# A change to a kernel

A Trainium2 kernel in raw Bass. Each change is traced through the code before it is run; then its result is given, and at the end why.

## The inputs

From the reference program:

~~~python
kernel_name = 'mk_sandwich_d2_jaxref_r8_4a3301'
~~~

The reference program's inputs, by name, type and shape:

~~~text
L0_attn_x: float32 [2, 1024, 128]
L0_attn_Wq: float32 [512, 128]
L0_attn_Wk: float32 [512, 128]
L0_attn_Wv: float32 [1024, 128]
L0_ffn_gate_w: float32 [8, 128]
L0_ffn_w1: float32 [8, 128, 128]
L0_ffn_b1: float32 [8, 128]
L0_ffn_w2: float32 [8, 128, 128]
L0_ffn_b2: float32 [8, 128]
L0_ffn_w3: float32 [8, 128, 128]
L0_ffn_b3: float32 [8, 128]
L0_ffn_sw1: float32 [256, 128]
L0_ffn_sw2: float32 [256, 128]
L0_ffn_sw3: float32 [128, 256]
L1_attn_Wq: float32 [128, 128]
L1_attn_bq: float32 [128]
L1_attn_Wk: float32 [128, 128]
L1_attn_bk: float32 [128]
L1_attn_Wv: float32 [128, 128]
L1_attn_bv: float32 [128]
L1_attn_Wo: float32 [128, 128]
L1_attn_bo: float32 [128]
L1_ffn_wqkv: float32 [2, 128, 1536]
L1_ffn_q_scale: float32 [2, 64]
L1_ffn_k_scale: float32 [2, 64]
L1_ffn_wo: float32 [2, 512, 128]
L1_ffn_ln_g: float32 [2, 128]
L1_ffn_ln_b: float32 [2, 128]
L1_ffn_w1: float32 [2, 128, 682]
L1_ffn_b1: float32 [2, 682]
L1_ffn_w2: float32 [2, 341, 128]
L1_ffn_b2: float32 [2, 128]
~~~

## The kernel

This version passes the check below. Parts that the changes do not touch are left out, as marked.

~~~python
from contextlib import ExitStack
import concourse.bass as bass
from concourse import mybir
F32 = mybir.dt.float32
BF16 = mybir.dt.bfloat16
U32 = mybir.dt.uint32
U16 = mybir.dt.uint16
ALU = mybir.AluOpType
ACT = mybir.ActivationFunctionType
AX_X = mybir.AxisListType.X
P = 128
D = 128
BATCH, SEQ = 2, 1024
TOK = BATCH * SEQ
TILES = TOK // P
# ... lines 16 to 27 left out
DEPTH, H2, HD2, WIN = 2, 8, 64, 64
# ... lines 29 to 91 left out
SPREADS += [("ffn", l, b, g) for l in range(DEPTH) for b in range(BATCH) for g in range(HALF)]
# ... lines 93 to 113 left out
def build(nc, a, out):
    with ExitStack() as ctx:
# ... lines 116 to 119 left out
        x_sb = sb("x_sb", [P, TILES, D])
        xn = sb("xn", [P, TILES, D])
# ... lines 122 to 124 left out
        stats = sb("stats", [P, TILES, 6])
        mv = sb("mv", [P, TILES, 2])
        sd = sb("sd", [P, TILES])
        rstd = sb("rstd", [P, TILES])
        eps_c = sb("eps_c", [P, 1])
        tpre = sb("tpre", [P, 2])
        ps = ctx.enter_context(nc.psum_tensor("ps", [P, 8, CH], F32))
# ... lines 132 to 161 left out
        work2 = sb("work2", [P, DEPTH * 3 * INNER])
# ... lines 163 to 167 left out
        iota8 = sb("iota8", [P, TILES, E0])
# ... lines 169 to 175 left out
        gmax = sb("gmax", [P, TILES])
        gsum = sb("gsum", [P, TILES])
        top_i = sb("top_i", [P, TILES, E0], U32)
# ... lines 179 to 184 left out
        v_nat = sb("v_nat", [P, TILES, P])
# ... lines 186 to 209 left out
        w4qkv = work2[:, :].rearrange("p (l n) -> p l n", l=DEPTH)
        w4o = w0v[:, 0:4, :].rearrange("p s c -> p (s c)").rearrange("p (l n c) -> p l n c", l=DEPTH, c=P)
        b4 = sb("b4", [P, DEPTH, 9])
# ... lines 213 to 215 left out
        rot_c, at = carve(0, TILES, 2, HD2)
        rot_s, at = carve(at, TILES, 2, HD2)
# ... lines 218 to 220 left out
        hT, at = carve(at, WIN + TOK)
        gbuf, at = carve(at, 2, 3, CH)
        w4up, at = carve(at, DEPTH, 2 * HID)
        w4down, at = carve(at, DEPTH, 3, P)
        qk_scale, at = carve(at, DEPTH, 2, HD2)
# ... lines 226 to 242 left out
        d_va = pf[:, 5632:6656].rearrange("p (n c) -> p n c", n=2)
        d_vs = pf[:, 6656:7680].rearrange("p (n c) -> p n c", n=2)
# ... lines 245 to 333 left out
        s_c_pv = sem("s_c_pv")
        s_c_o = sem("s_c_o")
        s_c_back = sem("s_c_back")
        s_c_on = sem("s_c_on")
        s_c_onT = sem("s_c_onT")
        s_c_oT = sem("s_c_oT")
        s_c_bp = sem("s_c_bp")
        s_c_by = sem("s_c_by")
        s_c_y = sem("s_c_y")
        s_c_yc = sem("s_c_yc")
        s_ld_d = sem("s_ld_d")
        s_ld_r = sem("s_ld_r")
        s_d_qkp = sem("s_d_qkp")
        s_d_vp = sem("s_d_vp")
        s_d_m = sem("s_d_m")
        s_d_sq = sem("s_d_sq")
        s_d_ss = sem("s_d_ss")
        s_d_cl = sem("s_d_cl")
        s_d_rn = sem("s_d_rn")
        s_d_add = sem("s_d_add")
        s_d_kq = sem("s_d_kq")
        s_d_qkt = sem("s_d_qkt")
        s_d_qT = sem("s_d_qT")
        s_d_kT = sem("s_d_kT")
        s_d_v = sem("s_d_v")
        s_d_addk = sem("s_d_addk")
        s_d_vs = sem("s_d_vs")
        s_d_s = sem("s_d_s")
        s_d_nm = sem("s_d_nm")
        s_d_nm8 = sem("s_d_nm8")
        s_d_e = sem("s_d_e")
        s_d_rr = sem("s_d_rr")
        s_d_p = sem("s_d_p")
        s_d_pt = sem("s_d_pt")
        s_d_pT = sem("s_d_pT")
        s_d_pTa = sem("s_d_pTa")
        s_d_o = sem("s_d_o")
        s_d_oT = sem("s_d_oT")
        s_d_w = sem("s_d_w")
        s_d_z = sem("s_d_z")
        s_f_hT = sem("s_f_hT")
        s_d_hT = sem("s_d_hT")
        s_f_hp = sem("s_f_hp")
        s_f_xn = sem("s_f_xn")
        s_f_xp = sem("s_f_xp")
        s_f_yT = sem("s_f_yT")
        s_f_g = sem("s_f_g")
        s_f_a = sem("s_f_a")
        s_f_ge = sem("s_f_ge")
        s_f_u = sem("s_f_u")
        s_f_y = sem("s_f_y")
        s_f_z = sem("s_f_z")
# ... lines 386 to 391 stand in the diff
                sp.dma_start(x_sb[:, b * QT:(b + 1) * QT, :],
                             a["L0_attn_x"][b].rearrange("(t p) d -> p t d", p=P)).then_inc(s_ld_x[b], 16)
            load_x(0)
            sp.dma_start(ident[:, :], a["c_ident"]).then_inc(s_ld_w0, 16)
            sp.dma_start(wnat[:, 0:4, :], a["L0_attn_Wq"].rearrange("(n p) d -> p n d", p=P)).then_inc(s_ld_w0, 16)
            sp.dma_start(wnat[:, 4:8, :], a["L0_attn_Wk"].rearrange("(n p) d -> p n d", p=P)).then_inc(s_ld_w0, 16)
            sp.dma_start(wnat[:, 8:16, :], a["L0_attn_Wv"].rearrange("(n p) d -> p n d", p=P)).then_inc(s_ld_wv, 16)
            load_x(1)
            for i, w in enumerate(("L0_ffn_w1", "L0_ffn_w2", "L0_ffn_w3")):
                sp.dma_start(fnat[:, 8 * i:8 * i + 8, :], a[w].rearrange("e h d -> h e d")).then_inc(s_ld_f, 16)
            sp.dma_start(fnat[:, 24:26, :], a["L0_ffn_sw1"].rearrange("(n p) d -> p n d", p=P)).then_inc(s_ld_f, 16)
            sp.dma_start(fnat[:, 26:28, :], a["L0_ffn_sw2"].rearrange("(n p) d -> p n d", p=P)).then_inc(s_ld_f, 16)
            sp.dma_start(fnat[:, 28:30, :], a["L0_ffn_sw3"].rearrange("d (n i) -> d n i", n=2)).then_inc(s_ld_f, 16)
            for i, w in enumerate(("L0_ffn_gate_w", "L0_ffn_b1", "L0_ffn_b2", "L0_ffn_b3")):
                sp.dma_start(gnat[8 * i:8 * i + 8, :], a[w]).then_inc(s_ld_f, 16)
            sp.dma_start(sel_f[:, :, :, :], a["c_sel"]).then_inc(s_ld_f, 16)
            sp.dma_start(iota8[:, :, :], a["c_iota8"]).then_inc(s_ld_f, 16)
            for i, w in enumerate(("L1_attn_Wq", "L1_attn_Wk", "L1_attn_Wv", "L1_attn_Wo")):
                sp.dma_start(nat3[:, i, :], a[w]).then_inc(s_ld_c, 16)
            for i, w in enumerate(("L1_attn_bq", "L1_attn_bk")):
                for g in range(GROUPS):
                    r = 4 * HD1 * g
                    sp.dma_start(b3n[r:r + 4 * HD1, i:i + 1], a[w][r:r + 4 * HD1].rearrange("(j e) -> e j", j=4),
                                 allow_slow_non_contiguous=True).then_inc(s_ld_c, 16)
            sp.dma_start(b3n[:, 2:3], a["L1_attn_bv"].rearrange("(d o) -> d o", o=1)).then_inc(s_ld_c, 16)
            sp.dma_start(rel[:, :], a["c_rel"]).then_inc(s_ld_c, 16)
            sp.dma_start(c_mask[:, :].bitcast(U16), a["c_cmask"]).then_inc(s_ld_c, 16)
            sp.dma_start(b3o[:, :], a["L1_attn_bo"].rearrange("(d o) -> d o", o=1)).then_inc(s_ld_c, 16)
            def c_store(b):
                for w in range(2):
                    sp.wait_ge(s_c_r2, 2 * b + w + 1)
                    sp.dma_start(scr[w, :, b, :, :].rearrange("n p c -> p n c"), c_part[b][:, w, :, :])\
                      .then_inc(s_c_scr, 16)
            def c_stack(s):
                g, b, buf = s % GROUPS, s // GROUPS, s % 3
                heads = slice(4 * HD1 * g, 4 * HD1 * (g + 1))
                sp.dma_start(c_q2[buf][0:FAR, :, :].bitcast(U16), a["c_far"][0, g, 0:FAR]).then_inc(s_c_stack[buf], 16)
                sp.dma_start(c_k2[buf][0:FAR, :, :].bitcast(U16), a["c_far"][1, g, 0:FAR]).then_inc(s_c_stack[buf], 16)
                sp.dma_start(c_k2[buf][SHALLOW:DEEP, :, :].bitcast(U16), a["c_far"][1, g, FAR:FAR + 3])\
                  .then_inc(s_c_stack[buf], 16)
                for part, times in enumerate((3, 3, 2)):
                    r = FAR + 24 * part
                    q = scr[0, part, b, heads, :].rearrange("(e j) n -> e (j n)", j=4)
                    k = scr[1, 0:times, b, heads, :].rearrange("t (e j) n -> t e (j n)", j=4)
                    sp.dma_start(c_q2[buf][r:r + HD1 * times, :, :].rearrange("p j n -> p (j n)"),
                                 q.unsqueeze(0).to_broadcast([times, HD1, 4 * SEQ])).then_inc(s_c_stack[buf], 16)
                    sp.dma_start(c_k2[buf][r:r + HD1 * times, :, :].rearrange("p j n -> p (j n)"), k)\
                      .then_inc(s_c_stack[buf], 16)
            c_store(0)
            sp.wait_ge(s_c_scr, 32)
            c_stack(0)
            c_stack(1)
            for s in range(SEQS):
                sp.wait_ge(s_c_split, 4 * (s + 1))
                sp.dma_start(m_scr[s % 2].rearrange("n p c -> p n c"), c_np[:, :, :]).then_inc(s_c_mout, 16)
                sp.wait_ge(s_c_mout, 16 * (s + 1))
                sp.dma_start(c_q2[s % 3][SHALLOW:DEEP, :, :],
                             m_scr[s % 2].rearrange("n (j t) c -> n j (t c)", j=4)).then_inc(s_c_mrow, 16)
                if s == 0:
                    sp.wait_ge(s_e_x2, UNITS_B)
                    c_stack(2)
                    c_store(1)
                    sp.wait_ge(s_c_scr, 64)
                if 1 <= s and s + 2 < SEQS:
                    sp.wait_ge(s_c_turned, NPARTS * s)
                    c_stack(s + 2)
                if s == 1:
                    sp.wait_ge(s_ld_z, 1)
                    sp.dma_start(w4qkv[:, :, :], a["L1_ffn_wqkv"].rearrange("l d n -> d l n")).then_inc(s_ld_d, 16)
                    sp.dma_start(w4o, a["L1_ffn_wo"].rearrange("l (n p) d -> p l n d", p=P)).then_inc(s_ld_d, 16)
            sp.wait_ge(s_y2, 1)
            sp.dma_start(base_c, a["c_rotc"].rearrange("(t p) n d -> p t n d", p=P)).then_inc(s_ld_r, 16)
            sp.dma_start(base_s, a["c_rots"].rearrange("(t p) n d -> p t n d", p=P)).then_inc(s_ld_r, 16)
            sp.dma_start(mask_f, a["c_mask"]).then_inc(s_ld_r, 16)
            sp.dma_start(w4up[:, :, :], a["L1_ffn_w1"].rearrange("l d n -> d l n")).then_inc(s_ld_d, 16)
            for l in range(DEPTH):
                for m, (r, n) in enumerate(M1):
                    sp.dma_start(w4down[0:n, l, m, :], a["L1_ffn_w2"][l, r:r + n, :]).then_inc(s_ld_d, 16)
                    for part in range(2):
                        sp.dma_start(b4[0:n, l, 3 * part + m:3 * part + m + 1],
                                     a["L1_ffn_b1"][l, HID * part + r:HID * part + r + n]
                                     .rearrange("(d o) -> d o", o=1)).then_inc(s_ld_d, 16)
                for m, w in enumerate(("L1_ffn_b2", "L1_ffn_ln_g", "L1_ffn_ln_b")):
# ... lines 475 to 480 stand in the diff
                    sp.dma_start(out[b, g * CH:(g + 1) * CH].rearrange("(t p) d -> p t d", p=P),
# ... lines 482 to 489 stand in the diff
        def _(pe):
            def norm_in(k):
                for g in range(NCH):
                    pe.wait_ge(s_xn, NCH * k + g + 1)
                    for i in range(4):
                        ins = pe.transpose(ps[:, g, i * P:(i + 1) * P], xn[:, 4 * g + i, :], ident[:, :])
                    ins.then_inc(s_xTp, 1)
            def norm_out(k, src=yT):
                for g in range(NCH):
                    for i in range(4):
                        t = 4 * g + i
                        ins = pe.transpose(ps[:, g, i * P:(i + 1) * P], src[:, t * P:(t + 1) * P], ident[:, :])
                    ins.then_inc(s_yp, 1)
            def half_in(k, b, g, bank):
                pe.wait_ge(s_xn, group_no(k, b, g))
                for i in range(4):
                    ins = pe.transpose(ps[:, bank, i * P:(i + 1) * P], xn[:, QT * b + 4 * g + i, :], ident[:, :])
                ins.then_inc(s_xTp, 1)
            def half_out(k, b, g, bank, src=yT):
                for i in range(4):
                    t = QT * b + 4 * g + i
                    ins = pe.transpose(ps[:, bank, i * P:(i + 1) * P], src[:, t * P:(t + 1) * P], ident[:, :])
                ins.then_inc(s_yp, 1)
            def turn_w0(g):
                for i in range(4):
                    ins = pe.transpose(ps[:, 4 + g, i * P:(i + 1) * P], wnat[:, 4 * g + i, :], ident[:, :])
                ins.then_inc(s_w0p, 1)
            def turn_f(g):
                if g == 0:
                    pe.wait_ge(s_ld_f, 16 * 12)
                    pe.wait_ge(s_a_v1, 1)
                elif g == 7:
                    pe.wait_ge(s_ft, g)
                    pe.wait_ge(s_a_oadd, 4)
                else:
                    pe.wait_ge(s_ft, g)
                if g == 8:
                    ins = pe.transpose(ps[:, 7, 0:STRIP], gnat[:, :], ident[0:STRIP, 0:STRIP])
                else:
                    for i in range(min(4, 30 - 4 * g)):
                        ins = pe.transpose(ps[:, 7, i * P:(i + 1) * P], fnat[:, 4 * g + i, :], ident[:, :])
                ins.then_inc(s_fp, 1)
            def a_proj_q(m):
                b, p = m // PAIRS, m % PAIRS
                for n in range(2):
                    ins = pe.matmul(ps[:, n, :], w0q[:, p, :], xT[:, b * SEQ + n * CH:b * SEQ + (n + 1) * CH],
                                    start=True, stop=True)
                ins.then_inc(s_a_projq, 1)
            def a_proj_k(m):
                b, p = m // PAIRS, m % PAIRS
                for n in range(2):
                    ins = pe.matmul(ps[:, 2 + n, :], w0k[:, p, :], xT[:, b * SEQ + n * CH:b * SEQ + (n + 1) * CH],
# ... lines 542 to 950 left out
                    c_project(1, ((1, 1),))
                if u == 20:
                    c_project_v(1)
                if u == UNITS + 2:
                    pe.wait_ge(s_c_fl, 8)
                    pe.wait_ge(s_c_v, 4)
                if u % UNITS == 1 and 1 <= u // UNITS <= SEQS:
                    c_turn_max(u // UNITS - 1)
                for c in range(DONE[u], DONE[u + 1]):
                    c_turned(c)
                    kt = ended(c - 2)
                    if kt is not None:
                        c_weigh((c - 2) // NPARTS, kt)
                    if c >= NPARTS and c % NPARTS == 5:
                        c_turn_out(c // NPARTS - 1)
                    if c == NPARTS * (SEQS - 1) + 20:
                        c_join(0)
                        c_join(1)
            c_weigh(SEQS - 1, QT - 2)
            c_weigh(SEQS - 1, QT - 1)
            c_turn_out(SEQS - 1)
            c_join(2)
            c_join(3)
            pe.wait_ge(s_c_yc, NCH)
            norm_out(2)
            norm_in(3)
            pe.wait_ge(s_d_init, 1)
            def proj_qk(l, t):
                    n, par = TILES * l + t, t % 2
                    pe.wait_ge(s_d_hT, NCH * l + t // 4 + 1)
                    if exists(t, -1):
                        pe.wait_ge(s_d_m, n)
                        pe.wait_ge(s_d_sq, n)
                    for i in range(2):
                        ins = pe.matmul(ps[:, i, :], hT[:, WIN + t * P:WIN + (t + 1) * P], w4qkv[:, l, i * INNER:(i + 1) * INNER],
                                        start=True, stop=True)
                    ins.then_inc(s_d_qkp, 1)
            def step(l, t, piece=None):
                    n, par = TILES * l + t, t % 2
                    if exists(t, 0):
                        pe.wait_ge(s_d_kq, n + 1)
                        if exists(t, -2):
                            pe.wait_ge(s_d_pTa, n - 1)
                            pe.wait_ge(s_d_pT, n - 1)
                        for i in range(2 * 4):
                            ins = pe.transpose(ps[:, 4 + i // 4, (i % 4) * P:(i % 4 + 1) * P],
                                               d_kq[par][:, i * P:(i + 1) * P], ident[:, :])
                        ins.then_inc(s_d_qkt, 1)
                    if exists(t, 0):
                        if exists(t, -2):
                            pe.wait_ge(s_d_z, n - 1)
                        if exists(t, -1):
# ... lines 1003 to 1010 stand in the diff
                        for i in range(2):
# ... lines 1012 to 1017 stand in the diff
                            pe.matmul(o[0:WIN, 0:WIN], d_qT[r:r + HD2, m, 0:WIN], d_kT[r:r + HD2, par, m, 0:WIN],
                                      start=False, stop=False, skip_group_check=True)
                            pe.matmul(o[0:WIN, WIN:P], d_qT[r:r + HD2, m, 0:WIN], d_kT[r:r + HD2, 1 - par, m, WIN:P],
                                      start=False, stop=False, skip_group_check=True)
                            ins = pe.matmul(o[WIN:P, :], d_qT[r:r + HD2, m, WIN:P], d_kT[r:r + HD2, par, m, :],
                                            start=False, stop=True, skip_group_check=True)
                        ins.then_inc(s_d_s, 1)
                    if piece:
                        piece()
                    if exists(t, -1):
                        pe.wait_ge(s_d_p, n)
                        for h in range(H2):
                            ins = pe.transpose(ps[:, 4 + h // 4, (h % 4) * P:(h % 4 + 1) * P],
                                               d_p[:, 1 - par, h, :], ident[:, :])
                        ins.then_inc(s_d_pt, 1)
                    if exists(t, -2):
                        pe.wait_ge(s_d_oT, n - 1)
                        if exists(t, 0):
                            pe.wait_ge(s_d_v, n + 1)
                        elif t == TILES + 1:
                            pe.wait_ge(s_d_z, n - 1)
                        for m in range(4):
                            ins = pe.matmul(ps[:, 3, 0:P], w4o[:, l, m, :], d_o[:, par, m, :],
                                            start=(m == 0), stop=(m == 3))
                        ins.then_inc(s_d_w, 1)
                    if exists(t, 3):
                        proj_qk(l, t + 3)
# ... lines 1045 to 1052 stand in the diff
                        for h in range(H2):
                            r, m = HD2 * (h % 2), h // 2
                            for i, v in enumerate((d_vs, d_va)):
                                ins = pe.matmul(ps[r:r + HD2, 2, m * P + i * WIN:m * P + (i + 1) * WIN],
                                                v[:, 1 - par, h * HD2:(h + 1) * HD2],
                                                d_pT[:, 4 * (h % 2) + m, i * WIN:(i + 1) * WIN], start=True, stop=True,
                                                skip_group_check=True)
                        ins.then_inc(s_d_o, 1)
            def ffn_in(l, c, bank):
                pe.wait_ge(s_f_hT, NCH * l + c + 1)
                for i in range(4):
                    t = 4 * c + i
                    ins = pe.transpose(ps[:, bank, i * P:(i + 1) * P], hT[:, WIN + t * P:WIN + (t + 1) * P],
                                       ident[:, :])
                ins.then_inc(s_f_hp, 1)
            def ffn_turn(l, c, bank):
                pe.wait_ge(s_f_xn, NCH * l + c + 1)
                for i in range(4):
                    ins = pe.transpose(ps[:, bank, i * P:(i + 1) * P], xn[:, 4 * c + i, :], ident[:, :])
                ins.then_inc(s_f_xp, 1)
            def up(l, j):
                c, m = j // 3, j % 3
                r, n = M1[m]
                gate_bank, up_bank = ring(j)
                x = yT[:, c * CH:(c + 1) * CH]
                pe.wait_ge(s_f_yT, NCH * l + (c + 1 if j else 2))
                if j == 1:
                    pe.wait_ge(s_d_e, TILES * (l + 1))
                if j == 3:
                    pe.wait_ge(s_d_z, TILES * (l + 1) + 1)
                if j >= 4:
                    pe.wait_ge(s_f_u, 3 * NCH * l + j - 1)
                pe.matmul(ps[0:n, gate_bank, :], w4up[:, l, HID + r:HID + r + n], x, start=True, stop=True)\
                  .then_inc(s_f_g, 1)
                pe.matmul(ps[0:n, up_bank, :], w4up[:, l, r:r + n], x, start=True, stop=True).then_inc(s_f_a, 1)
            def down(l, c):
                for m, (r, n) in enumerate(M1):
                    pe.wait_ge(s_f_u, 3 * NCH * l + 3 * c + m + 1)
                    if m == 0 and c >= 2:
                        pe.wait_ge(s_f_z, NCH * l + c - 1)
                    ins = pe.matmul(ps[:, 6 + c % 2, :], w4down[0:n, l, m, :], gbuf[0:n, c % 2, m, :],
                                    start=(m == 0), stop=(m == 2))
                ins.then_inc(s_f_y, 1)
            def last_out(c):
                pe.wait_ge(s_f_z, NCH + c + 1)
                if c >= 2:
                    pe.wait_ge(s_yn, group_no(3, c // 2 - 1, c % 2))
                half_out(3, c // 2, c % 2, c % 2, xT)
            for l in range(DEPTH):
                last = l == DEPTH - 1
                if l == 0:
                    proj_qk(l, 0)
                    proj_qk(l, 1)
# ... lines 1106 to 1110 left out
                pe.wait_ge(s_d_m, TILES * (l + 1))
                pe.wait_ge(s_d_sq, TILES * (l + 1))
# ... lines 1113 to 1155 left out
        def _(dve):
            ch = Chain(dve, s_dve)
            def normalise_stats(n, src):
                for t in range(TILES):
                    ch.link(dve.bn_stats(stats[:, t, :], src(t)))
                ch.settle()
                for t in range(TILES):
# ... lines 1163 to 1166 left out
            def norm_in(k):
# ... lines 1168 to 1172 left out
                for t in range(TILES):
# ... lines 1174 to 1177 left out
            def norm_out(k):
# ... lines 1179 to 1183 left out
                for t in range(TILES):
# ... lines 1185 to 1289 left out
            def gate_part(b, r):
# ... lines 1291 to 1295 left out
                else:
                    dve.sem_inc(s_G, 1)
# ... lines 1298 to 1514 left out
            ch.link(dve.memset(d_vs[:, 0, :], 0.0))
            ch.link(dve.memset(d_kT[:, :, :, :], 0.0))
            dve.wait_ge(s_ld_r, 16 * 3)
            ch.link(dve.tensor_copy(mask_b, mask_f[:, 1:2, :].to_broadcast([P, TILES, P])))
            ch.settle()
            for b in range(BATCH):
                ch.link(dve.tensor_copy(mask_b[:, b * QT, :], mask_f[:, 0, :]))
            ch.settle()
            dve.wait_ge(s_ld_d, 16 * 31)
            dve.wait_ge(s_xT, NCH * 4)
            dve.sem_inc(s_d_z, 1)
            dve.sem_inc(s_d_init, 1)
            def shift(c, done):
                o, n = c * CH, 1 - c % 2
                dve.tensor_copy(hT[0:64, WIN + o:WIN + o + CH], xT[0:64, o:o + CH])
                dve.tensor_copy(hT[64:P, WIN + o + n:WIN + o + CH], xT[64:P, o + n - 1:o + CH - 1]).then_inc(done, 1)
            def tables(l, b):
                sc, t0 = qk_scale[:, l, :, :], b * QT
                for n in range(2):
                    ch.link(dve.tensor_tensor(rot_c[:, t0:t0 + QT, n, :], base_c[:, :, n, :],
                                              sc[:, n:n + 1, :].to_broadcast([P, QT, HD2]), ALU.mult))
                    for half in range(2):
                        d, e = 32 * half, 32 * (1 - half)
                        ch.link(dve.tensor_tensor(rot_s[:, t0:t0 + QT, n, d:d + 32], base_s[:, :, n, d:d + 32],
                                                  sc[:, n:n + 1, e:e + 32].to_broadcast([P, QT, 32]), ALU.mult))
            def rotate(l, t, between=None):
                    n, par = TILES * l + t, t % 2
                    qk = ps[:, 0:2, :].rearrange("p n (h d) -> p n h d", d=HD2)
                    mA = d_mA[:, par, :].rearrange("p (n h d) -> p n h d", n=2, d=HD2)
                    mB = d_mB[:, par, :].rearrange("p (n h d) -> p n h d", n=2, d=HD2)
                    def heads(v):
                        return v.rearrange("p t n d -> p n t d").to_broadcast([P, 2, H2, v.shape[3]])
                    dve.wait_ge(s_d_qkp, n + 1)
                    if exists(t, -2):
                        dve.wait_ge(s_d_add, n - 1)
                    dve.tensor_tensor(mA, qk, heads(rot_c[:, t:t + 1, :, :]), ALU.mult)
                    if between:
                        between()
                    for d, e in ((0, 32), (32, 0)):
                        ins = dve.tensor_tensor(mB[:, :, :, d:d + 32], qk[:, :, :, e:e + 32],
                                                heads(rot_s[:, t:t + 1, :, d:d + 32]), ALU.mult)
                    ins.then_inc(s_d_m, 1)
            def add_keys(l, t):
                    n, par = TILES * l + t, t % 2
                    if exists(t, -2):
                        dve.wait_ge(s_d_qkt, n - 1)
                    dve.wait_ge(s_d_m, n + 1)
                    dve.tensor_tensor(d_kq[par][:, INNER:2 * INNER], d_mA[:, par, INNER:2 * INNER],
                                      d_mB[:, par, INNER:2 * INNER], ALU.add).then_inc(s_d_addk, 1)
            def norms(l, t):
                    n, par = TILES * l + t, t % 2
                    dve.wait_ge(s_d_sq, n + 1)
                    dve.tensor_reduce(ss[:, par, :], d_sq[:, par, :].rearrange("p (h d) -> p h d", d=HD2),
                                      AX_X, ALU.add).then_inc(s_d_ss, 1)
                    dve.wait_ge(s_d_ss, n + 1)
                    dve.tensor_scalar(ss[:, par, :], ss[:, par, :], 1e-24, None, ALU.max).then_inc(s_d_cl, 1)
            def step(l, t, piece=None):
                    n, par = TILES * l + t, t % 2
# ... lines 1573 to 1580 stand in the diff
                                          AX_X, ALU.max).then_inc(s_d_nm, 1)
                        dve.wait_ge(s_d_nm, n + 1)
                        dve.scalar_tensor_tensor(out=d_nm8[:, par, :].rearrange("p (c m) -> p c m", c=2),
                                                 in0=d_nm[:, par, :].rearrange("p (c m) -> p c m", c=2), scalar=-1.0,
                                                 in1=d_rn[:, par, 0:H2].rearrange("p (m c) -> p c m", c=2),
                                                 op0=ALU.mult, op1=ALU.mult).then_inc(s_d_nm8, 1)
                    if exists(t, -1):
# ... lines 1588 to 1593 stand in the diff
                        dve.tensor_tensor(z, ps[:, 3, 0:P], z, ALU.add).then_inc(s_d_z, 1)
                    if exists(t, 2):
                        norms(l, t + 2)
                    if piece:
# ... lines 1598 to 1614 stand in the diff
                half_stats("ffn", l, b, g, lambda i: ps[:, c % 2, i * P:(i + 1) * P])
                half_aggr(b, g)
            def ffn_xn(l, c):
                b, g = c // HALF, c % HALF
                dve.wait_ge(s_rs, 2 * spread_no("ffn", l, b, g))
                for i in range(4):
                    t = 4 * c + i
                    ins = dve.tensor_scalar(xn[:, t, :], ps[:, c % 2, i * P:(i + 1) * P], mv[:, t, 0:1],
                                            rstd[:, t:t + 1], ALU.subtract, ALU.mult)
                ins.then_inc(s_f_xn, 1)
            def gated(l, j):
                c, m = j // 3, j % 3
                k, n = 3 * NCH * l + j, M1[m][1]
                dve.wait_ge(s_f_a, k + 1)
                dve.wait_ge(s_f_ge, k + 1)
                dve.scalar_tensor_tensor(out=gbuf[0:n, c % 2, m, :], in0=ps[0:n, ring(j)[1], :],
                                         scalar=b4[0:n, l, m:m + 1], in1=gbuf[0:n, c % 2, m, :],
                                         op0=ALU.add, op1=ALU.mult).then_inc(s_f_u, 1)
            def add_down(l, c):
                dve.wait_ge(s_f_y, NCH * l + c + 1)
                z = xT[:, c * CH:(c + 1) * CH]
                dve.scalar_tensor_tensor(out=z, in0=ps[:, 6 + c % 2, :], scalar=b4[:, l, 6:7], in1=z,
                                         op0=ALU.add, op1=ALU.add).then_inc(s_f_z, 1)
            def next_shift(l, c):
                dve.wait_ge(s_f_z, NCH * l + c + 1)
                shift(c, s_d_hT)
            def last_stats(c):
                out_stats(3, c // 2, c % 2, c % 2)
                half_aggr(c // 2, c % 2)
            def last_norm(c):
                half_norm(3, c // 2, c % 2, c % 2, spread_no("out", 3, c // 2, c % 2))
            for c in range(NCH):
                shift(c, s_d_hT)
            tables(0, 0)
            tables(0, 1)
            ch.settle()
            rotate(0, 0)
            add_keys(0, 0)
            norms(0, 0)
            rotate(0, 1)
            add_keys(0, 1)
            norms(0, 1)
            rotate(0, 2)
            for l in range(DEPTH):
                last = l == DEPTH - 1
                for t in range(12):
                    step(l, t)
                step(l, 12, lambda: shift(0, s_f_hT))
                step(l, 13, lambda: shift(1, s_f_hT))
                def first_stats():
                    ffn_stats(l, 0)
                    ffn_stats(l, 1)
# ... lines 1667 to 1669 left out
                step(l, 15, lambda: shift(2, s_f_hT))
# ... lines 1671 to 1674 left out
                dve.wait_ge(s_d_z, TILES * (l + 1) + 1)
                shift(3, s_f_hT)
# ... lines 1677 to 1701 left out
                else:
                    add_keys(l + 1, 0)
# ... lines 1704 to 1717 left out
                else:
                    rotate(l + 1, 1)
                    add_down(l, 3)
                    add_keys(l + 1, 1)
# ... lines 1722 to 1728 left out
        def _(act):
            def norm_in(k):
                act.wait_ge(s_var, (1, 0, 0, 3)[k])
                act.activation(sd[:, :], mv[:, :, 1], ACT.Sqrt, bias=eps_c[:, 0:1]).then_inc(s_sd, 1)
                for g in range(NCH):
                    act.wait_ge(s_xTp, NCH * k + g + 1)
                    act.copy(xT[:, g * CH:(g + 1) * CH], ps[:, g, :]).then_inc(s_xT, 1)
# ... lines 1736 to 1738 left out
            def half_in(k, b, g, bank):
                act.wait_ge(s_xTp, group_no(k, b, g))
                act.copy(xT[:, b * SEQ + g * CH:b * SEQ + (g + 1) * CH], ps[:, bank, :]).then_inc(s_xT, 1)
# ... lines 1742 to 1744 left out
            def turned_g(b, g, bank):
                act.wait_ge(s_gTp, HALF * b + g + 1)
                act.copy(gT[:, b * SEQ + g * CH:b * SEQ + (g + 1) * CH], ps[0:STRIP, bank, :]).then_inc(s_gT, 1)
            def turned_f(g):
                act.wait_ge(s_fp, g + 1)
                src = ps[:, 7, :]
                if g < 6:
                    slot = (0, 2, 1)[g // 2]
                    act.copy(fT[:, 4 * (g % 2):4 * (g % 2) + 4, slot, :],
                             src.rearrange("p (n c) -> p n c", n=4)).then_inc(s_ft, 1)
                elif g < 8:
                    n = (4, 2)[g - 6]
                    act.copy(swT[:, 4 * (g - 6):4 * (g - 6) + n, :],
                             src[:, 0:n * P].rearrange("p (n c) -> p n c", n=n)).then_inc(s_ft, 1)
                else:
                    act.copy(gateT[:, :], src[:, 0:E0])
                    act.copy(fb[:, :, :], src[:, E0:4 * E0].rearrange("p (n e) -> p e n", n=3)).then_inc(s_ft, 1)
# ... lines 1762 to 1765 left out
            for n, w in enumerate((w0q, w0k)):
                act.wait_ge(s_w0p, n + 1)
                act.copy(w[:, :, :], ps[:, 4 + n, :].rearrange("p (n c) -> p n c", n=PAIRS)).then_inc(s_w0a, 1)
            half_in(0, 0, 0, 0)
            half_in(0, 0, 1, 1)
            def a_evac_q(m):
                act.wait_ge(s_a_projq, m + 1)
                act.copy(q_st[:, :].rearrange("p (n c) -> p n c", n=2), ps[:, 0:2, :]).then_inc(s_a_q, 1)
            def a_evac_v(m):
                act.wait_ge(s_a_projv0, m + 1)
                act.copy(a_v[m % 2][:, 0:4, :].rearrange("p (n k) c -> p n (k c)", n=2), (ps[:, 0:2, :] if m else ps[:, 4:6, :])).then_inc(s_a_v0, 1)
# ... lines 1777 to 1784 left out
            def copy_out(m, u):
                act.wait_ge(s_a_trans, 2 * (NU * m + u) + 1)
                c, q = u // 4, (u // 2 % 2) * P
                act.copy(a_pT[:, c % 2, u % 2, 0:4, q:q + P],
# ... lines 1789 to 1833 left out
            def shared_out(c):
                act.wait_ge(s_sh_z, c + 1)
                act.copy(yT[:, c * CH:(c + 1) * CH], ps[:, 4, :]).then_inc(s_sh_y, 1)
            def mask(k):
# ... lines 1838 to 1840 left out
                act.copy(e_mask[:, k % 2, :], ps[:, 1, :]).then_inc(s_e_mask, 1)
# ... lines 1842 to 1856 left out
            def c_part0(b, w):
                act.wait_ge(s_c_fl, 4 * b + 2 * w + 2)
                act.copy(c_part[b][:, w, 0, :], c_fl[b][w]).then_inc(s_c_p0, 1)
            def c_part1(b, w):
                act.wait_ge(s_c_r1, 2 * b + w + 1)
                act.copy(c_part[b][:, w, 1, :], c_fl[b][w]).then_inc(s_c_p1, 1)
            def c_value(b, g):
                act.wait_ge(s_c_projv, 2 * b + g + 1)
                act.copy(v_nat[:, QT * b + 4 * g:QT * b + 4 * g + 4, :].rearrange("p k c -> p (k c)"), ps[:, 5 + g, :])\
# ... lines 1866 to 1930 left out
                act.wait_ge(s_c_turned, c + 1)
                act.activation(c_p[:, kt % 2, j0:j0 + heads, q0 - kt * P:q0 - kt * P + n],
                               ps[:, 4 + c % 2, 0:heads * n].rearrange("p (h n) -> p h n", n=n), ACT.Exp)\
                   .then_inc(s_c_exp, 1)
            def c_out(s):
                if s >= 1:
                    act.wait_ge(s_c_back, s)
                for bank in range(2):
                    act.wait_ge(s_c_pv, QT * s + 4 * bank + 4)
                    act.copy(c_o[:, bank * CH:(bank + 1) * CH], ps[:, 6 + bank, :]).then_inc(s_c_o, 1)
            def c_join(c):
                act.wait_ge(s_c_onT, c + 1)
                act.copy(c_oT[:, c * CH:(c + 1) * CH], ps[:, c % 2, :]).then_inc(s_c_oT, 1)
                act.wait_ge(s_c_y, c + 1)
                act.activation(yT[:, c * CH:(c + 1) * CH], ps[:, 2 + c % 2, :], ACT.Identity,
                               bias=bias_y[:, 0:1]).then_inc(s_c_yc, 1)
            for u in range(SLOTS):
                if u % UNITS == 1 and 1 <= u // UNITS <= SEQS:
                    c_negate(u // UNITS - 1)
                for c in range(DONE[u], DONE[u + 1]):
                    c_soft(c)
                    if c >= NPARTS and c % NPARTS == 3:
                        c_out(c // NPARTS - 1)
                    if c == NPARTS * (SEQS - 1) + 20:
                        c_join(0)
                        c_join(1)
            c_out(SEQS - 1)
            c_join(2)
            c_join(3)
            act.wait_ge(s_c_yc, NCH)
            act.sem_inc(s_y2, 1)
            norm_out(2)
            norm_in(3)
            def square(l, t):
                    n, par = TILES * l + t, t % 2
                    if exists(t, -2):
                        act.wait_ge(s_d_ss, n - 1)
                    act.wait_ge(s_d_m, n + 1)
                    act.activation(d_sq[:, par, :], ps[:, 0:2, :].rearrange("p n c -> p (n c)"), ACT.Square)\
                       .then_inc(s_d_sq, 1)
            def step(l, t, piece=None):
                    n, par = TILES * l + t, t % 2
                    if exists(t, 0):
                        act.wait_ge(s_d_qkt, n + 1)
                        act.copy(d_qT, ps[:, 4, :].rearrange("p (m c) -> p m c", m=4)).then_inc(s_d_qT, 1)
                        act.copy(d_kT[:, par, :, :], ps[:, 5, :].rearrange("p (m c) -> p m c", m=4))\
                           .then_inc(s_d_kT, 1)
                    if exists(t, -2):
                        act.wait_ge(s_d_o, n - 1)
                        act.copy(d_o[:, par, :, :], ps[:, 2, :].rearrange("p (m c) -> p m c", m=4))\
                           .then_inc(s_d_oT, 1)
                    if piece:
# ... lines 1983 to 1992 stand in the diff
                        act.wait_ge(s_d_pt, n)
                        act.copy(d_pT[:, 0:4, :].rearrange("p h c -> p (h c)"), ps[:, 4, :]).then_inc(s_d_pTa, 1)
                    if exists(t, 0):
                        act.wait_ge(s_d_nm8, n + 1)
                        for h in range(H2):
                            hd = 2 * (h % 4) + h // 4
                            ins = act.activation(d_p[:, par, h, :], ps[:, 6 + h // 4, (h % 4) * P:(h % 4 + 1) * P],
                                                 ACT.Exp, bias=d_nm8[:, par, h:h + 1],
                                                 scale=d_rn[:, par, hd:hd + 1],
                                                 accum_out=d_sum[:, par, h:h + 1])
                        ins.then_inc(s_d_e, 1)
            def ffn_yT(l, c):
                act.wait_ge(s_f_xp, NCH * l + c + 1)
                act.activation(yT[:, c * CH:(c + 1) * CH], ps[:, c % 2, :], ACT.Identity,
                               bias=b4[:, l, 8:9], scale=b4[:, l, 7:8]).then_inc(s_f_yT, 1)
            def gelu(l, j):
                c, m = j // 3, j % 3
                n = M1[m][1]
                act.wait_ge(s_f_g, 3 * NCH * l + j + 1)
                if c >= 2:
                    act.wait_ge(s_f_y, NCH * l + c - 1)
                act.activation(gbuf[0:n, c % 2, m, :], ps[0:n, ring(j)[0], :], ACT.Gelu,
                               bias=b4[0:n, l, 3 + m:4 + m]).then_inc(s_f_ge, 1)
            for l in range(DEPTH):
                if l == 0:
                    for t in range(2):
                        square(l, t)
                for t in range(15):
                    step(l, t)
                def both_yT():
                    ffn_yT(l, 0)
                    ffn_yT(l, 1)
                step(l, 15, both_yT)
                step(l, 16, lambda: gelu(l, 0))
                gelu(l, 1)
                step(l, 17)
                for j in range(2, 3 * NCH):
                    gelu(l, j)
                    if j == 4:
                        ffn_yT(l, 2)
                    if j == 6:
                        ffn_yT(l, 3)
                    if l + 1 < DEPTH:
                        if j == 9:
                            square(l + 1, 0)
                if l + 1 < DEPTH:
                    square(l + 1, 1)
                    act.activation(tpre[:, 1:2], eps_c[:, 0:1], ACT.Exp)
        @block.gpsimd
        def _(pool):
            def norm_out(k):
                for g in range(NCH):
# ... lines 2045 to 2074 left out
            pool.sem_inc(s_e_y, 2)
# ... lines 2076 to 2156 left out
            def add_queries(l, t):
                    n, par = TILES * l + t, t % 2
                    kq = d_kq[par]
                    pool.wait_ge(s_d_m, n + 1)
                    if exists(t, -2):
# ... lines 2162 to 2164 left out
            def unit_norm(l, t):
                    n, par = TILES * l + t, t % 2
# ... lines 2167 to 2174 left out
            def step(l, t):
                    n, par = TILES * l + t, t % 2
# ... lines 2177 to 2180 left out
                    if exists(t, 2):
                        unit_norm(l, t + 2)
                    if exists(t, 3):
# ... lines 2184 to 2191 left out
            for l in range(DEPTH):
                for t in range(TILES):
# ... lines 2194 to 2199 left out
                if l + 1 < DEPTH:
# ... lines 2201 to 2204 left out
def _constants():
# ... lines 2206 to 2211 left out
    c["c_iota8"] = np.ascontiguousarray(np.broadcast_to(np.arange(E0, dtype=f), (P, TILES, E0)))
# ... lines 2213 to 2238 left out
    scale = np.power(base[None, :], ((pos - SEQ // 2) / f(WIN // 2))[:, None])
# ... lines 2240 to 2244 left out
    seen = (q % WIN <= k) & (k <= q % WIN + WIN)
    first = seen & ~((q < WIN) & (k < WIN))
    swap = lambda m: np.where(q < WIN, np.roll(m, WIN, axis=1), m)
# ... lines 2248 to 2298 left out
~~~

## The check

Each version is built for the chip and then run in the instruction-level simulator with its race detector on. The run must end, and the outputs must be finite and agree with the reference within bounds. A version can fail by a data race, a semaphore race, a deadlock, NaN or inf, wrong values, a read of memory that it has not written, or a refusal by the build. The simulator fills memory that was never written with NaN and refuses most reads of bytes that still belong to an earlier tile.

## Change 1, to the kernel above

~~~diff
--- before.py
+++ after.py
@@ -386,6 +386,10 @@
         s_d_init = sem("s_d_init")
         STACK = 16 * 9
         block = ctx.enter_context(nc.Block())
+        def exists(t, shift):
+            return 0 <= t + shift < TILES
+        def shifted(n):
+            return 16 * (2 * n - (n + TILES - 1) // TILES)
         @block.sync
         def _(sp):
             def load_x(b):
@@ -475,6 +479,15 @@
                     sp.dma_start(b4[:, l, 6 + m:7 + m], a[w][l].rearrange("(d o) -> d o", o=1)).then_inc(s_ld_d, 16)
                 for m, w in enumerate(("L1_ffn_q_scale", "L1_ffn_k_scale")):
                     sp.dma_start(qk_scale[:, l, m, :], a[w][l].partition_broadcast(P)).then_inc(s_ld_d, 16)
+            for l in range(DEPTH):
+                for t in range(TILES):
+                    n, par = TILES * l + t, t % 2
+                    sp.wait_ge(s_d_v, n + 1)
+                    if exists(t, -2):
+                        sp.wait_ge(s_d_o, n - 1)
+                    sp.dma_start(d_vs[0:WIN, par, :], d_va[0:WIN, par, :]).then_inc(s_d_vs, 16)
+                    if exists(t, -1):
+                        sp.dma_start(d_vs[WIN:P, par, :], d_va[WIN:P, 1 - par, :]).then_inc(s_d_vs, 16)
             for b in range(BATCH):
                 for g in range(HALF):
                     sp.wait_ge(s_res, group_no(3, b, g))
@@ -482,8 +495,6 @@
                                  x_sb[:, tiles_of(b, g), :]).then_inc(s_out, 16)
             sp.wait_ge(s_out, 16 * NCH)
         NU = 2 * QT
-        def exists(t, shift):
-            return 0 <= t + shift < TILES
         def ring(j):
             return (0, 1) if j == 0 else (6, 7) if j == 1 else (4, 5) if j % 2 == 0 else (2, 3)
         @block.tensor
@@ -1003,8 +1014,6 @@
                             pe.wait_ge(s_d_v, n)
                         pe.matmul(ps[:, 3, :], hT[:, WIN + t * P:WIN + (t + 1) * P], w4qkv[:, l, 2 * INNER:3 * INNER],
                                   start=True, stop=True).then_inc(s_d_vp, 1)
-                        pe.wait_ge(s_d_qT, n + 1)
-                        pe.wait_ge(s_d_kT, n + 1)
                     if exists(t, 0):
                         if exists(t, -1):
                             pe.wait_ge(s_d_e, n)
@@ -1012,6 +1021,8 @@
                             pe.matmul(ps[:, 6 + i, :].rearrange("p (h c) -> p h c", c=P), ident_b[:, :],
                                       mask_b[:, t:t + 1, :].to_broadcast([P, 4, P]),
                                       start=True, stop=False, skip_group_check=True)
+                        pe.wait_ge(s_d_qT, n + 1)
+                        pe.wait_ge(s_d_kT, n + 1)
                         for h in range(H2):
                             r, m = HD2 * (h % 2), h // 2
                             o = ps[:, 6 + h % 2, m * P:(m + 1) * P]
@@ -1045,8 +1056,7 @@
                     if exists(t, -1):
                         pe.wait_ge(s_d_pTa, n)
                         pe.wait_ge(s_d_pT, n)
-                        if exists(t, -2):
-                            pe.wait_ge(s_d_vs, n)
+                        pe.wait_ge(s_d_vs, shifted(n))
                         pe.wait_ge(s_d_v, n)
                         if exists(t, -2):
                             pe.wait_ge(s_d_oT, n - 1)
@@ -1573,8 +1583,6 @@
                     def inverse():
                         dve.wait_ge(s_d_e, n + 1)
                         dve.reciprocal(d_rr[:, par, :], d_sum[:, par, :]).then_inc(s_d_rr, 1)
-                    if t == 0:
-                        add_keys(l, 2)
                     if exists(t, 0):
                         dve.wait_ge(s_d_s, n + 1)
                         dve.tensor_reduce(d_nm[:, par, :], ps[:, 6:8, :].rearrange("p n (h c) -> p (n h) c", c=P),
@@ -1588,6 +1596,8 @@
                         dve.wait_ge(s_d_pt, n)
                         dve.tensor_copy(d_pT[:, 4:8, :].rearrange("p h c -> p (h c)"), ps[:, 5, :])\
                            .then_inc(s_d_pT, 1)
+                    if exists(t, 2):
+                        add_keys(l, t + 2)
                     if exists(t, -2):
                         dve.wait_ge(s_d_w, n - 1)
                         z = xT[:, (t - 2) * P:(t - 1) * P]
@@ -1598,17 +1608,8 @@
                         piece()
                     if exists(t, 3):
                         rotate(l, t + 3, inverse)
-                        add_keys(l, t + 3)
                     elif exists(t, 0):
                         inverse()
-                    if exists(t, 0):
-                        if exists(t, -1):
-                            dve.wait_ge(s_d_v, n)
-                            if exists(t, -2):
-                                dve.wait_ge(s_d_o, n - 1)
-                            dve.tensor_copy(d_vs[WIN:P, par, :], d_va[WIN:P, 1 - par, :]).then_inc(s_d_vs, 1)
-                        else:
-                            dve.sem_inc(s_d_vs, 1)
             def ffn_stats(l, c):
                 b, g = c // HALF, c % HALF
                 dve.wait_ge(s_f_hp, NCH * l + c + 1)
@@ -1983,10 +1984,11 @@
                         piece()
                     if exists(t, 0):
                         act.wait_ge(s_d_vp, n + 1)
-                        if exists(t, -1):
-                            act.wait_ge(s_d_vs, n)
-                        act.copy(d_va[:, par, :], ps[:, 3, :])
-                        act.copy(d_vs[0:WIN, par, :], ps[0:WIN, 3, :]).then_inc(s_d_v, 1)
+                        if n >= 2:
+                            act.wait_ge(s_d_vs, shifted(n))
+                        if exists(t, -2):
+                            act.wait_ge(s_d_o, n - 1)
+                        act.copy(d_va[:, par, :], ps[:, 3, :]).then_inc(s_d_v, 1)
                     if exists(t, 2):
                         square(l, t + 2)
                     if exists(t, -1):
~~~

### Trace

1. Hunks in order.
 - Helpers: `exists` moves up; `shifted(n)` is new and counts `s_d_vs`.
 - Sync queue: a new loop of DMAs from `d_va` to `d_vs`, +16 each on `s_d_vs`, waiting on `s_d_v` and `s_d_o`.
 - PE scores: the `s_d_qT`/`s_d_kT` waits move behind the mask matmuls into banks 6 and 7.
 - PE values: the wait becomes `pe.wait_ge(s_d_vs, shifted(n))`, now also at t=1.
 - DVE: `add_keys(l, t + 2)` inside step t replaces `add_keys(l, 2)` at t=0 and `add_keys(l, t + 3)`; the `d_vs` copy and its waits go.
 - ACT: only `d_va` is written; new waits on `s_d_vs` (n >= 2) and `s_d_o`.

2. Does `shifted` count correctly? Tile t=0 of a layer issues one DMA, every other tile two. shifted(1) = 16*(2-1) = 16; shifted(2) = 16*(4-1) = 48; shifted(16) = 16*(32-1) = 496; shifted(17) = 16*(34-2) = 512. By hand: tiles 0..16 give 1+30+1 = 32 DMAs, 512. The last PE wait, l=1, t=16, is shifted(32) = 16*62 = 992, which is everything issued. The totals agree.

3. Are the operands legal? Both DMA sides are slices of `pf`, so one dtype and no cast. Partitions 0:64 go to 0:64 and 64:128 to 64:128, with 512 contiguous elements per partition. SBUF to SBUF on the sync queue is allowed. Dim 0 alone carries partitions.

4. Who wrote the bytes read? At t=0, `d_vs[WIN:P, 0, :]` receives no DMA. In layer 0 the line `ch.link(dve.memset(d_vs[:, 0, :], 0.0))` fills it. In layer 1 it holds tile 14's finite values, as the removed `else: dve.sem_inc(s_d_vs, 1)` branch also left it. Slot 1 is filled on both halves at tile 1 before the first read at t=2. No unwritten read there.

5. Can `d_va` be overwritten under a DMA? Tile n's copy writes slot n%2. Its upper half is read by tile n-1's second DMA, its lower half by tile n-2's first. ACT waits shifted(n), the total of all DMAs of tiles 0..n-1, for n >= 2. At n=2 that is 48, all three issued. At n=1, slot 1 has no earlier DMA reader, so memory is safe. PE reads of the slot two tiles back end at `act.wait_ge(s_d_o, n - 1)`.

6. Can `d_vs` be overwritten under PE? Tile n's DMAs wait `s_d_o >= n - 1`, the value product of tile n-2. For l=1, t=0 and 1 the wait is absent, but `s_d_v` 17 and 18 come from ACT after its step 17 of layer 0 waited `s_d_o` 16. Ordered.

7. Is each intermediate value of `s_d_vs` unambiguous? The Trainium skill's DMA page says completion is not FIFO per issuing engine, and that with two DMAs in flight on one semaphore the later one's increments can fill an earlier wait. So for PE's wait on shifted(n), what keeps tile n's DMAs from starting before tiles 0..n-1 have all landed? Tile n's DMAs need `s_d_v >= n+1`, given by ACT's copy of tile n.
 - n=5: ACT waited shifted(5) = 16*(10-1) = 144 first, so nothing of tile 5 is in flight below 144. Unambiguous.
 - n=16: ACT waits 496 first. Unambiguous.
 - n=1: `if n >= 2` skips the wait, and `exists(1, -2)` is false.

8. Follow n=1. Sync sees `s_d_v` 1 and issues tile 0's DMA (16). It next waits only `s_d_v >= 2`; no `s_d_o` wait applies at t=1. ACT's second copy needs `s_d_vp` 2, which PE issues in step 1 well ahead of its wait `s_d_vs >= 16`. No printed line on ACT, PE or sync between these waits for tile 0's DMA. So two DMAs of tile 1 can be in flight with tile 0's, and +16 from either may satisfy PE's 16 while `d_vs[0:WIN, 0, :]` has not landed. In time, tile 0's copy very probably lands first, because PE meanwhile waits for scores, exponentials and `s_d_p`; but time is not an order. This is a wait that different increments can meet.

9. Does the moved `add_keys` deadlock? Step t issues tile t+2, for t = 0..13, tiles 2..15; tiles 0 and 1 precede the loop. It waits `s_d_qkt` n+1, PE's transposes of tile t at the start of PE step t, already implied by `s_d_s` n+1. PE first needs tile t+2 in step t+2. `rotate(l, t + 3)` reuses the `d_mA` slot of tile t+1, whose key sum ran in step t-1 on the same engine. The line where Pool or another waits `s_d_addk` is left out, so a Pool cycle cannot be excluded from print alone, nor is one shown.

10. Do the mask matmuls lose an order? For t >= 1 `pe.wait_ge(s_d_e, n)` covers ACT's reads of banks 6 and 7, and DVE's maximum through `s_d_nm8`. For t=0 of layer 1 the last users are `add_down` on DVE and the GELU read of bank 6. The ACT waits formerly in front carried no printed DVE order past `s_d_m`, and GELU reaches PE through `s_f_u`. The `s_f_z` waits that would cover `add_down(0, 3)` lie in lines left out. The scores themselves still follow both moved waits.

11. Do the removed DVE waits on `s_d_v` and `s_d_o` guard anything else? The DVE read of bank 3 waits `s_d_w`, and PE issued that product after `s_d_v` n+1. Closed. ACT's wait on `s_d_vs` needs tile n-1's DMAs, which need ACT's previous copy and an older `s_d_o`; no cycle.

12. Weighing: values, counts, slots and operands hold. The one fault found is step 8, present on every run as a missing order, though timing hides its effect on values. A detector that follows increments should report it at step t=1 of layer 0; one that takes a queue's DMAs as in-order would let it through. The forecast is a semaphore race on `s_d_vs`.

Verdict before the run: it fails with a semaphore race (chance of passing: 36 in 100).

### Result

The version failed with a semaphore race.

~~~text
SemaphoreRace: PE (I-5954) waits for semaphore $218 s_d_vs >= 16, which can be met by SP (I-243) (incremented it to 16) and also by SP (I-246) (incremented it to 48): on hardware the wait may pass after either.
~~~

## Trying a fix

Steps 7 and 8 found it. PE's wait for 16 on `s_d_vs` counts I-243, tile 0's only DMA; I-246 belongs to tile 1, whose two DMAs bring the total to 48. The guard `if n >= 2` lets ACT release tile 1 early. ACT must first wait for 16 at n=1.

~~~diff
--- before.py
+++ after.py
@@ -1985,5 +1985,5 @@
                     if exists(t, 0):
                         act.wait_ge(s_d_vp, n + 1)
-                        if n >= 2:
+                        if n >= 1:
                             act.wait_ge(s_d_vs, shifted(n))
                         if exists(t, -2):
~~~

Tile 1's DMAs follow `s_d_v` 2, which now follows ACT's wait for 16, so every increment left uncounted comes after the counted one. Later tiles already had this order. Tile 0's DMA needs only `s_d_v` 1, so the new wait closes no cycle. What remains is a second fault behind the first: the earlier mask matmuls in layer 1 or the moved `add_keys`, whose partners lie partly in left-out lines. A pass is likely. Chance of passing: 84 in 100.

The patched version passed the check.

The pass confirms that the missing order at n=1 was the fault; a chip run was not made. The patch cures it. It gives up the overlap of ACT's copy of tile 1 with tile 0's DMA, which the memory of slot 1 does not need. A wait for `shifted(n)` on the sync queue, before tile 1's DMAs, would be the narrower place. The moved `add_keys` and mask matmuls passed only together with the rest.

## Why change 1 failed

The rule is on the Trainium skill's DMA page: a DMA's semaphore counts engines that finish independently, so with two DMAs in flight on one semaphore the later one can fill the earlier wait. An increment that a `>=` wait does not count is safe when ordered after that wait or after the counted increments.

In the passing kernel DVE alone incremented `s_d_vs`, by 1 per tile, in its queue order. In the changed kernel, by that page, a chip could read stale `d_vs[0:WIN, 0, :]`; PE's intervening waits make it improbable (not run).

The trace in hindsight. Steps 7 and 8 decided it and hold: n=1 is the one tile with DMAs before it for which ACT's guard skipped the wait. The counts of step 2 hold too. A detail of step 4 is wrong: at the start of layer 1 the upper half of slot 0 of `d_vs` holds tile 13's values, which tile 14's second DMA moved from `d_va[WIN:P, 1 - par, :]`. They are finite, so its conclusion stands.

Step 9 left a Pool cycle open and step 10 the order after `add_down(0, 3)`, both for left-out lines. The patched version keeps both places and passes, so the simulator found neither a deadlock nor a race there; for the chip they remain not run.

To carry over. When a copy moves from a compute engine to DMAs that share one semaphore, check for each partial wait that the increments of the next DMAs are ordered after that wait or after the earlier DMAs have landed, above all at first trips where a guard such as `if n >= 2` is skipped.
